# A change to a kernel

A Trainium2 kernel in Tile for eight cores. Each change is traced through the code before it is run; then its result is given, and at the end why.

## The inputs

From the reference program:

~~~python
kernel_name = 'mk_sandwich_d1_jaxref_r4_9863d5'
~~~

The reference program's inputs, by name, type and shape, before any split over the cores:

~~~text
L0_attn_hidden_states: bfloat16 [2, 2048, 1024]
L0_attn_w_qkv: bfloat16 [1536, 1024]
L0_attn_b_qkv: bfloat16 [1536]
L0_attn_w_dense: bfloat16 [1024, 1024]
L0_attn_b_dense: bfloat16 [1024]
L0_ffn_W_base: bfloat16 [1024, 1024]
L0_ffn_b_base: bfloat16 [1024]
L0_ffn_W_router: bfloat16 [8, 1024]
L0_ffn_A: bfloat16 [8, 16, 1024]
L0_ffn_B: bfloat16 [8, 1024, 16]
~~~

## The kernel

This version passes the check below. Parts that the changes do not touch are left out, as marked.

~~~python
import functools
import itertools
import numpy as np
import ml_dtypes
from concourse import mybir
import concourse.bass as bass
from concourse.masks import make_identity
ACT = mybir.ActivationFunctionType
ALU = mybir.AluOpType
F32 = mybir.dt.float32
BF = mybir.dt.bfloat16
ALL8 = ("core_a", "core_b", "hbm")
EPS = 1e-5
SM_SCALE = 1.0 / 32.0
PACE = 0.55
# ... lines 16 to 50 left out
def kernel(tc, ins, outs):
# ... lines 52 to 58 left out
    G = [list(range(8))]
# ... lines 60 to 71 left out
    with (
        tc.tile_pool(name="const", bufs=1) as cst,
        tc.tile_pool(name="wts", bufs=1) as wts,
        tc.tile_pool(name="work", bufs=2) as wk,
        tc.tile_pool(name="pp", bufs=4) as ppool,
        tc.tile_pool(name="small", bufs=3) as sm,
        tc.tile_pool(name="psS", bufs=2, space=bass.MemoryType.PSUM) as psS,
        tc.tile_pool(name="psV", bufs=2, space=bass.MemoryType.PSUM) as psV,
        tc.tile_pool(name="psO", bufs=1, space=bass.MemoryType.PSUM) as psO,
    ):
# ... lines 82 to 89 left out
        with tc.collective(replica_groups=G, shared_outs=shared, sems=22) as cc:
            sems = list(cc.sems)
            def bcast(dst, src, pattern, acq):
                s = sems.pop(0)
# ... lines 94 to 106 left out
            xv = x_in[0].rearrange("(t jj c i) f -> c jj i t f", c=4, i=64, jj=2)
            def load_x(lo, hi):
                for jj in range(2):
                    nc.sync.dma_start(
                        out=xt[jj * 64 : jj * 64 + 64, lo:hi, :],
                        in_=xv[bass.ds(c_sp, 1), jj, :, lo:hi].rearrange("c i t f -> (c i) t f"),
# ... lines 113 to 116 left out
            nc.sync.dma_start(out=wnv[:, 0], in_=wv[:, 0])
            nc.sync.dma_start(out=VG[:, 0, :, :].rearrange("r p f -> p r f"), in_=zero[:].unsqueeze(1).broadcast_to([64, 8, 264]))
            brow = cst.tile([12, 128], BF, name="brow")
            bview = b_qkv[:].rearrange("(h k s d) -> h s k d", h=2, k=4, s=6, d=32)
            for h in range(2):
                nc.sync.dma_start(out=brow[h * 6 : h * 6 + 6, :].rearrange("o (k d) -> o k d", k=4), in_=bview[h])
            bv = cst.tile([1, 256], BF, name="bv")
            nc.sync.dma_start(
                out=bv[:].rearrange("o (k d) -> o k d", k=8),
                in_=b_qkv[:].rearrange("(o k s d) -> o s k d", o=1, k=8, s=6)[:, 5],
            )
            ones1 = cst.tile([1, 128], BF, name="ones1")
            nc.gpsimd.memset(ones1[:], 1.0)
            onesb = cst.tile([128, 128], BF, name="onesb")
            nc.gpsimd.memset(onesb[:], 1.0)
            euler = cst.tile([128, 1], F32, name="euler")
            nc.gpsimd.memset(euler[:], float(np.e))
            mhalf = cst.tile([128, 1], F32, name="mhalf")
            nc.gpsimd.memset(mhalf[:], -0.5)
            iota8 = cst.tile([128, 8], F32, name="iota8")
# ... lines 137 to 146 stand in the diff
                return get
            bank_a, bank_b, bank_all = banks("oA"), banks("oB"), banks("oA", "oB", "acc", "acc")
            def stage(n):
                return wk.tile([128, 1288], BF, tag="stage", name="stage", bufs=3)[:, :n]
            order = tc.manual_schedule()
            order.__enter__()
            def warm(n):
                ps = psS.tile([128, 1024], F32, tag="S", name="warm")
                for _ in range(n):
                    nc.tensor.matmul(ps[:, 0:320], lhsT=ident, rhs=ctab[:], start=True, stop=True)
            ptw = [None, None]
            for e in (1, 0):
                ptw[e] = psS.tile([128, 1024], F32, tag="S", name="ptw")[:].bitcast(BF)[:, 0:1024]
                for n in range(8):
                    nc.tensor.transpose(ptw[e][:, n * 96 : n * 96 + 96], w_nat[:, 2 * n + e, :], ident[0:96, 0:96])
            ev, od = (p[:, 0:768].rearrange("p (k s d) -> p s k d", k=8, s=3) for p in ptw)
            mkv = stage(512)
            nc.scalar.copy(out=mkv[:, 0:256].rearrange("p (k d) -> p k d", k=8), in_=od[:, 1])
            nc.vector.tensor_copy(out=mkv[:, 256:512].rearrange("p (k d) -> p k d", k=8), in_=od[:, 2])
# ... lines 166 to 195 left out
            def rstd_of(mv):
                r = sm.tile([128, 1], F32, tag="rstd", name="rstd")
                ve = sm.tile([128, 1], F32, tag="ve", name="ve")
                nc.vector.tensor_scalar(out=ve[:], in0=mv[:, 1:2], scalar1=EPS, scalar2=None, op0=ALU.add)
# ... lines 200 to 207 left out
            def scaled(dst, src, mr):
                nc.vector.tensor_scalar(
                    out=dst, in0=src, scalar1=mr[0], scalar2=mr[1][:], op0=ALU.subtract, op1=ALU.mult
# ... lines 211 to 225 left out
            class Rope:
                def __init__(self, dst3, ps, bias_cols, nblk, t, act):
                    self.dst3, self.ps, self.nblk, self.t = dst3, ps, nblk, t
                    self.qb = wk.tile([128, 512], BF, tag="qb", name="qb")[:, : 128 * nblk]
                    if act:
                        for b in range(nblk):
                            blk = slice(b * 128, b * 128 + 128)
                            nc.scalar.activation(
                                out=self.qb[:, blk], in_=ps[:, blk], func=ACT.Identity, bias=bias_cols[:, b : b + 1]
                            )
                    else:
                        nc.vector.tensor_tensor(
                            out=self.blocks(self.qb),
                            in0=self.blocks(ps),
                            in1=bias_cols.unsqueeze(2).broadcast_to([128, nblk, 128]),
                            op=ALU.add,
                        )
                def blocks(self, a):
                    return a.rearrange("p (b t) -> p b t", b=self.nblk)
                def turn(self):
                    nblk = self.nblk
                    nc.tensor.matmul(self.ps, lhsT=perm, rhs=self.qb, start=True, stop=True)
                    t1 = wk.tile([128, 512], BF, tag="t1", name="t1")[:, : 128 * nblk]
                    t2 = wk.tile([128, 512], BF, tag="t2", name="t2")[:, : 128 * nblk]
                    cos = rope[:, self.t, 0].unsqueeze(1).broadcast_to([128, nblk, 128])
                    sin = rope[:, self.t, 1].unsqueeze(1).broadcast_to([128, nblk, 128])
                    nc.vector.tensor_tensor(out=self.blocks(t1), in0=self.blocks(self.qb), in1=cos, op=ALU.mult)
                    nc.vector.tensor_tensor(out=self.blocks(t2), in0=self.blocks(self.ps), in1=sin, op=ALU.mult)
                    four = lambda a: a.rearrange("p (b j q) -> p b j q", b=nblk, j=2)
                    nc.vector.tensor_tensor(out=self.dst3, in0=four(t1), in1=four(t2), op=ALU.add)
            VGf = VG[:, :, :, :].rearrange("r b p f -> (r b) p f")
            src_dv, src_sp = [], []
            for r in range(4):
                for eng, c, b4, dst in ((nc.vector, c_dv, b4_dv, src_dv), (nc.sync, c_sp, b4_sp, src_sp)):
                    if r == 0:
                        dst.append(eng.snap((b4 + c) * 9 + 1))
                    else:
# ... lines 263 to 276 stand in the diff
                    nc.vector.bn_stats(out=st[:, n, :], in_=xt[:, t, half(n)])
                return moments(st)
            def norm_scale(t, mr):
                xn = wk.tile([128, 1024], BF, tag="xn", name="xn")
                scaled(xn[:], xt[:, t, :], mr)
                return xn
# ... lines 283 to 289 stand in the diff
                for h in range(2):
                    for k in range(8):
                        nc.tensor.matmul(
                            bank[:, h * 128 : h * 128 + 128],
                            lhsT=WKV[:, k, h * 128 : h * 128 + 128],
                            rhs=xT[:, k, :],
                            start=(k == 0),
                            stop=(k == 7),
                        )
                    yield 0.53
                kown = wk.tile([128, 2, 2, 64], BF, tag="kown", name="kown")
                kdst3 = kown[:].rearrange("p j h q -> p h j q")
                if act:
                    turn = Rope(kdst3, bank[:, 0:256], biasT[:, 8:10], 2, t, act)
                vps = ps(F32, 256) if act else bank[:, 256:512]
                for k in range(8):
                    nc.tensor.matmul(vps, lhsT=xT[:, k, :], rhs=WKV[:, k, 256:512], start=(k == 0), stop=False)
                    if k == 3:
                        if act:
                            turn.turn()
# ... lines 310 to 312 left out
                if not act:
                    turn = Rope(kdst3, bank[:, 0:256], biasT[:, 8:10], 2, t, act)
                kdst = KGv[:, :, 1 + 2 * t : 3 + 2 * t, :].rearrange("p r b f -> p r (b f)")
                ksend = lambda: bcast(kdst, kown[:].rearrange("p j h q -> p (j h q)"), "R p f -> S p R f", kdst)
                if act:
                    ksend()
                vown = wk.tile([128, 8, 33], BF, tag="vown", name="vown")
                nc.gpsimd.memset(vown[:, :, 32:33], 1.0)
                vsrc = vps.rearrange("p (k d) -> p k d", k=8)
                if act:
                    nc.scalar.copy(out=vown[:, :, 0:32], in_=vsrc)
                else:
                    nc.vector.tensor_copy(out=vown[:, :, 0:32], in_=vsrc)
                vdst = VG[:, 1 + 2 * t : 3 + 2 * t, :, :].rearrange("r b p f -> r (b p) f")
                def rest():
                    if not act:
                        turn.turn()
                        ksend()
                    bcast(vdst, vown[:].rearrange("p k d -> p (k d)"), "R p f -> S R p f", vdst)
                    sent.add(t)
# ... lines 333 to 339 stand in the diff
                vd = wts.tile([128, 2, 2, 264], BF, name="Vd%d" % t)
                for r in range(4):
                    nc.vector.tensor_copy(out=kd[:, :, :, r, :], in_=KG[:, bass.ds(src_dv[r] + 2 * t, 2)])
                    nc.sync.dma_start(
                        out=vd[(r % 2) * 64 : (r % 2) * 64 + 64, :, r // 2, :],
                        in_=VGf[bass.ds(src_sp[r] + 2 * t, 2)].rearrange("b p f -> p b f"),
                    )
                for i in range(2):
                    Kd[2 * t + i] = kd[:, i]
                    Vd[2 * t + i] = vd[:, i]
                if t < 2:
                    nc.vector.tensor_copy(
                        out=KX[:, :, t, :],
                        in_=KG[:, bass.ds((b4_dv + 3) * 9 + 2 + 2 * t, 1)].rearrange("p b h k -> p (b h) k"),
                    )
                todo = (
                    ((VX56[0:64], row3 + is3 * 2), (VX56[64:128], row3 + 2), (VX7[0:64], row3 + 2)),
                    ((VX7[64:128], row3 + is3 * 4),),
                )
# ... lines 359 to 381 left out
            def tail_weights(ps):
                yield ("gap", 4)
                wd_nat, wb_nat, a_nat, r_nat, bb_nat = (nat[k] for k in ("wd_nat", "wb_nat", "a_nat", "r_nat", "bb_nat"))
                md = stage(1024)
                pt = ps(BF, 1024)
                for n in range(8):
                    nc.tensor.transpose(
                        pt[:, n * 128 : n * 128 + 128], wd_nat[:, n].rearrange("p k d -> p (k d)"), ident
                    )
                nc.vector.tensor_copy(out=md, in_=pt)
                yield 0.5
                bcast(WD[:], md, "R p f -> S p R f", WD[:])
                yield ("gap", 1)
                mf = stage(1288)
                pt = ps(BF, 1024)
                for n in range(8):
                    nc.tensor.transpose(pt[:, n * 128 : n * 128 + 128], wb_nat[:, n], ident)
                nc.vector.tensor_copy(out=mf[:, 0:1024], in_=pt)
                yield 0.5
                yield ("gap", 1)
                pt = ps(BF, 1024)
                nc.tensor.transpose(pt[:, 0:128], a_nat[:], ident)
                nc.tensor.transpose(pt[:, 128:136], r_nat[:], ident[0:8, 0:8])
                nc.tensor.transpose(pt[:, 136:264], bb_nat[:].rearrange("p e r -> p (e r)"), ident)
                nc.vector.tensor_copy(out=mf[:, 1024:1288], in_=pt[:, 0:264])
                yield 0.2
                bcast(WF[:], mf, "R p f -> S p R f", WF[:])
                yield ("gap", 6)
                sent.add("weights")
            QT = [wts.tile([128, 2, 2, 4, 64], BF, name="QT%d" % t) for t in range(4)]
            def project_half(t, h, ps, act=False):
                bank = ps(F32, 512)
                for blk in range(4):
                    c0 = (h * 4 + blk) * 128
                    for k in range(8):
                        nc.tensor.matmul(
                            bank[:, blk * 128 : blk * 128 + 128],
                            lhsT=WQ[:, k, c0 : c0 + 128],
                            rhs=xnT[t][:, k, :],
# ... lines 421 to 431 stand in the diff
            def attention(slots, maxima=None):
                todo = []
                step = 0
                def flush(upto):
                    while todo and todo[0][0] <= upto:
                        todo.pop(0)[1]()
                for j in slots:
                    t, jj = j // 2, j % 2
                    if jj == 0:
                        ctxT[t] = wk.tile([128, 8, 128], BF, tag="ctxT", name="ctxT", bufs=4)
                    yield ("slot", j)
                    mrow = maxima(j) if maxima is not None else None
                    for u in range(2):
                        tiles = [(j, 0), (j, 1)] + [(i, a) for i in range(max(0, j - 3), j) for a in range(2)]
                        if j == 5 or j == 7:
                            tiles.append("x")
                        if j == 6:
                            tiles.append("x6")
                        grp = Group(j, u, len(tiles))
                        diag = None
                        for n, tl in enumerate(tiles):
                            if tl == "x6" and mrow is None:
                                part = (PX[u][64:128], VX56[64:128])
                            else:
                                part = scores(j, u, tl, mrow)
                                step += 1
                            last = n == len(tiles) - 1
                            if n == 0:
                                diag = part
                            else:
                                todo.append((step + 2, functools.partial(grp.weigh, *part)))
                            if last:
                                todo.append((step + 2, functools.partial(grp.weigh, *diag)))
                                todo.append((step + 2, grp.normalise))
                                todo.append((step + 4, grp.transpose))
                            flush(step)
                            yield None
                flush(step + 9)
            def scores(j, u, tl, mrow):
                t, jj = j // 2, j % 2
                q = QT[t]
                S = psS.tile([128, 1024], F32, tag="S", name="S")
                krows = slice(0, 128)
                if mrow is None and spent[0] < WARM:
                    n = int((WARM - spent[0]) * 1950)
                    nc.tensor.matmul(S[:, 0:n], lhsT=ident, rhs=WKV[:, 0, 0:n], start=True, stop=True)
                spent[0] = 0.0
                if mrow is not None and tl == "x" and j == 5:
# ... lines 480 to 482 left out
                last = mrow is None
                for h in range(2):
                    for bk in range(2):
# ... lines 486 to 488 left out
                        rhs = q[rows, jj, h].rearrange("p b q -> p (b q)")
                        if tl == "x" and j == 5 or tl == "x6":
                            mine = slice(64, 128) if tl == "x6" else slice(0, 64)
                            nc.tensor.matmul(o[mine], lhsT=KX[rows, h, 0, :], rhs=rhs, start=True, stop=last)
                            if mrow is None:
                                rhs6 = QT[3][rows, 0, h].rearrange("p b q -> p (b q)")
                                nc.tensor.matmul(o[64:128], lhsT=KX[rows, h, 0, :], rhs=rhs6, start=True, stop=True)
                        elif tl == "x":
                            nc.tensor.matmul(
                                o, lhsT=KX[rows, h].rearrange("p n k -> p (n k)"), rhs=rhs, start=True, stop=last
                            )
                        else:
                            i, a = tl
                            lk = Kd[i][rows, h, 2 * a : 2 * a + 2, :].rearrange("p r k -> p (r k)")
                            nc.tensor.matmul(o, lhsT=lk, rhs=rhs, start=True, stop=last)
                        if mrow is not None:
                            for p in range(2):
                                g = bk * 4 + h * 2 + p
                                nc.tensor.matmul(
                                    S[krows, g * 128 : g * 128 + 128],
                                    lhsT=SEL[0][:, g, krows],
# ... lines 510 to 514 left out
                if mrow is not None:
# ... lines 516 to 518 left out
                if tl == "x" and j == 5 and mrow is None:
# ... lines 520 to 541 left out
                return P[:], Vd[tl[0]][:, tl[1], :]
            class Group:
# ... lines 544 to 546 left out
                def weigh(self, P, V):
                    if self.bank is None:
# ... lines 549 to 559 left out
                                    start=(self.n == 0 and h == 0 and bk == 0 and p == 0),
                                    stop=(self.n == self.count - 1),
                                    skip_group_check=True,
                                )
                    self.n += 1
                def normalise(self):
                    rec = REC[:, 2 * self.j + self.u, :].unsqueeze(2)
                    nc.vector.reciprocal(out=rec, in_=self.acc[:, :, 32:33])
                    self.cn = wk.tile([128, 8, 32], BF, tag="cn", name="cn")
                    nc.vector.tensor_tensor(
                        out=self.cn[:], in0=self.acc[:, :, 0:32], in1=rec.broadcast_to([128, 8, 32]), op=ALU.mult
                    )
                def transpose(self):
                    t, jj = self.j // 2, self.j % 2
                    pt = self.bank[:, 264:392].bitcast(BF)
                    cf = self.cn[:].rearrange("p g d -> p (g d)")
                    for h in range(2):
                        nc.tensor.transpose(pt[:, h * 128 : h * 128 + 128], cf[:, h * 128 : h * 128 + 128], ident)
                    dst = ctxT[t][:].rearrange("p (h u e) t -> p u h e t", h=2, u=2)[:, self.u]
                    nc.vector.tensor_copy(
# ... lines 580 to 586 stand in the diff
                for u in range(2):
                    mneg = sm.tile([128, 8], F32, tag="mneg", name="mneg")
                    for bk in range(2):
                        rows = slice(32 * (2 * u + bk), 32 * (2 * u + bk) + 32)
                        for h in range(2):
                            for p in range(2):
                                g = bk * 4 + h * 2 + p
                                lq = QT[t][rows, jj, h, 2 * p : 2 * p + 2, :].rearrange("p e q -> p (e q)")
                                S = psS.tile([128, 1024], F32, tag="S", name="S")
                                win = list(range(max(0, j - 3), j + 1))
                                for n, i in enumerate(win):
                                    o = S[:, n * 256 : n * 256 + 256]
                                    rk = Kd[i][rows, h, :, :].rearrange("p r k -> p (r k)")
                                    nc.tensor.matmul(o, lhsT=lq, rhs=rk, start=True, stop=False)
                                    nc.tensor.matmul(o, lhsT=ones1[:], rhs=VM[i], start=False, stop=(i != j))
                                    if i == j:
                                        nc.tensor.matmul(
                                            o[:, 0:64], lhsT=ident, rhs=cmask, start=False, stop=True, skip_group_check=True
                                        )
                                m2 = sm.tile([128, 2], F32, tag="m2", name="m2")
# ... lines 607 to 627 left out
                    out_.append(mT)
                return out_
            def route(hp):
# ... lines 631 to 641 left out
                yield ("gap", 2)
                ep = sm.tile([128, 1], F32, tag="ep", name="ep")
                nc.vector.tensor_scalar(out=ep[:], in0=ee[:], scalar1=1.0, scalar2=0.5, op0=ALU.add, op1=ALU.mult)
# ... lines 645 to 652 left out
                        op0=ALU.is_equal, op1=ALU.mult,
                    )
                nc.vector.tensor_tensor(out=g1[:], in0=g1[:], in1=g2[:], op=ALU.add)
                hw = sm.tile([128, 128], BF, tag="hw", name="hw", bufs=2)
                nc.vector.tensor_tensor(
                    out=hw[:].rearrange("p (e r) -> p e r", e=8),
                    in0=lg[:, 0:128].rearrange("p (e r) -> p e r", e=8),
                    in1=g1[:].unsqueeze(2).broadcast_to([128, 8, 16]),
                    op=ALU.mult,
                )
                return hw
            def post(t, fin, ps_):
                y = wk.tile([128, 1024], BF, tag="y", name="y")
                st = stats()
                for n in range(2):
                    ps = ps_(F32, 512)
                    for k in range(8):
                        nc.tensor.matmul(ps, lhsT=ctxT[t][:, k, :], rhs=WD[:, k, half(n)], start=(k == 0), stop=(k == 7))
                        if k % 2:
# ... lines 672 to 678 stand in the diff
                scaled(yn[:], y[:], mr)
                x1 = wk.tile([128, 1024], BF, tag="x1", name="x1")
                nc.vector.tensor_tensor(out=x1[:], in0=yn[:], in1=xt[:, t, :], op=ALU.add)
                yield ("gap", 1)
                st = stats()
                for n in range(2):
                    nc.vector.bn_stats(out=st[:, n, :], in_=x1[:, half(n)])
                mr = moments(st)
                yield ("gap", 3)
                xn = wk.tile([128, 1024], BF, tag="xn", name="xn")
                scaled(xn[:], x1[:], mr)
                yield ("gap", 2)
                xT = wk.tile([128, 8, 128], BF, tag="x1T", name="x1T")
                transposed(xT[:], xn[:], ps_(BF, 1024))
                yield 0.5
                yield ("gap", 2)
                hp = ps_(F32, 136)
                for k in range(8):
                    nc.tensor.matmul(hp, lhsT=xT[:, k, :], rhs=WF[:, k, 1024:1160], start=(k == 0), stop=(k == 7))
                yield 0.5
                gate = route(hp)
                next(gate)
                y2 = wk.tile([128, 1024], BF, tag="y", name="y")
                st = stats()
                for n in range(2):
                    ps = ps_(F32, 512)
                    for k in range(8):
                        nc.tensor.matmul(ps, lhsT=xT[:, k, :], rhs=WF[:, k, half(n)], start=(k == 0), stop=False)
                        if k % 2:
                            yield 0.53
# ... lines 709 to 726 stand in the diff
                scaled(yn[:], y2[:], mr)
                fin.append(wk.tile([128, 1024], BF, tag="fin", name="fin"))
                nc.vector.tensor_tensor(out=fin[0][:], in0=yn[:], in1=x1[:], op=ALU.add)
            def post_last(t, fin, between):
                ps_all = banks("acc", "acc")
                def shift_of(mr):
                    b = sm.tile([128, 1], F32, tag="shift", name="shift")
                    nc.vector.tensor_scalar(
                        out=b[:], in0=mr[0], scalar1=mr[1][:], scalar2=-1.0, op0=ALU.mult, op1=ALU.mult
                    )
                    return b
                S = psS.tile([128, 1024], F32, tag="S", name="S")
                st = stats()
                for n in range(2):
                    for k in range(8):
                        nc.tensor.matmul(S[:, half(n)], lhsT=ctxT[t][:, k, :], rhs=WD[:, k, half(n)], start=(k == 0), stop=False)
                    nc.tensor.matmul(S[:, half(n)], lhsT=ones1[:], rhs=bd_b[0:1, half(n)], start=False, stop=True)
                    nc.vector.bn_stats(out=st[:, n, :], in_=S[:, half(n)])
                    yield 1.9
                warm(14)
                mr = moments(st)
                z = wk.tile([128, 1024], BF, tag="y", name="y")
                st = stats()
                for n in range(2):
                    nc.vector.scalar_tensor_tensor(
                        out=z[:, half(n)], in0=S[:, half(n)], scalar=mr[1][:], in1=xt[:, t, half(n)], op0=ALU.mult, op1=ALU.add
                    )
                    nc.vector.bn_stats(out=st[:, n, :], in_=z[:, half(n)])
                b1 = shift_of(mr)
                mr = moments(st)
                warm(14)
                yield 1.9
                xn = wk.tile([128, 1024], BF, tag="xn", name="xn")
                for n in range(2):
                    scaled(xn[:, half(n)], z[:, half(n)], mr)
                xT = wk.tile([128, 8, 128], BF, tag="x1T", name="x1T")
                transposed(xT[:], xn[:], ps_all(BF, 1024), act=True)
                hp = ps_all(F32, 136)
                for k in range(8):
                    nc.tensor.matmul(hp, lhsT=xT[:, k, :], rhs=WF[:, k, 1024:1160], start=(k == 0), stop=(k == 7))
                S = psS.tile([128, 1024], F32, tag="S", name="S")
                for n in range(2):
                    for k in range(8):
                        nc.tensor.matmul(S[:, half(n)], lhsT=xT[:, k, :], rhs=WF[:, k, half(n)], start=(k == 0), stop=False)
                    nc.tensor.matmul(S[:, half(n)], lhsT=ones1[:], rhs=bb_b[0:1, half(n)], start=False, stop=False)
                hw = yield from route(hp)
                x1 = wk.tile([128, 1024], BF, tag="x1", name="x1")
                nc.vector.tensor_scalar(out=x1[:], in0=z[:], scalar1=b1[:], scalar2=None, op0=ALU.add)
# ... lines 775 to 784 left out
                    nc.vector.bn_stats(out=st[:, n, :], in_=S[:, half(n)])
                mr = moments(st)
                b2 = shift_of(mr)
                yn = wk.tile([128, 1024], BF, tag="yn", name="yn")
                f = wk.tile([128, 1024], BF, tag="fin", name="fin")
                nc.scalar.activation(
                    out=yn[:, half(1)], in_=S[:, half(1)], func=ACT.Identity, scale=mr[1][:], bias=b2[:]
                )
                nc.vector.scalar_tensor_tensor(
                    out=yn[:, half(0)], in0=S[:, half(0)], scalar=mr[1][:], in1=x1[:, half(0)], op0=ALU.mult, op1=ALU.add
                )
                nc.vector.tensor_scalar(out=f[:, half(0)], in0=yn[:, half(0)], scalar1=b2[:], scalar2=None, op0=ALU.add)
                nc.vector.tensor_tensor(out=f[:, half(1)], in0=yn[:, half(1)], in1=x1[:, half(1)], op=ALU.add)
                fin.append(f)
            def store(t):
                for b in range(2):
                    ov = out[b].rearrange("(j c i) f -> j c i f", c=4, i=64)
                    for jj in range(2):
                        nc.sync.dma_start(
# ... lines 804 to 811 stand in the diff
                store(t)
            def finish_last(t, between):
                fin = []
                yield from post_last(t, fin, between)
                for n in range(2):
                    bcast(OL[n][:, :, :], fin[0][:, half(n)], "R p f -> S R p f", OL[n][:, :, :])
                for n in range(2):
                    for b in range(2):
                        ov = out[b].rearrange("(j c i) f -> j c i f", c=4, i=64)
                        for jj in range(2):
                            (nc.sync if jj else nc.scalar).dma_start(
                                out=ov[2 * t + jj, :, :, half(n)], in_=OL[n][4 * b : 4 * b + 4, jj * 64 : jj * 64 + 64, :]
                            )
            def drain(g):
                for _ in g:
# ... lines 827 to 880 stand in the diff
            behind(kown0[0:1, 0, 0, 0:1], xt[0:1, 2, 0:1], xt[64:65, 2, 0:1], rope[0:1, 2, 0, 0:1])
            load_x(2, 4)
            load_rope(2, 4)
            gather(0)
# ... lines 885 to 912 stand in the diff
                nc.vector.tensor_reduce(out=rr[:, 0:1], in_=recf, axis=mybir.AxisListType.X, op=ALU.min)
                nc.vector.tensor_reduce(out=rr[:, 1:2], in_=recf, axis=mybir.AxisListType.X, op=ALU.max)
                bad = sm.tile([128, 2], BF, tag="bad", name="bad")
                nc.vector.tensor_scalar(
                    out=bad[:, 0:1], in0=rr[:, 0:1], scalar1=SAFE_LO, scalar2=0.0, op0=ALU.is_ge, op1=ALU.is_equal
                )
                nc.vector.tensor_scalar(
                    out=bad[:, 1:2], in0=rr[:, 1:2], scalar1=SAFE_HI, scalar2=0.0, op0=ALU.is_le, op1=ALU.is_equal
                )
                fps = bank_a(F32, 2)
                nc.tensor.matmul(fps, lhsT=onesb[:], rhs=bad[:], start=True, stop=True)
                fl = sm.tile([128, 16], BF, tag="fl", name="fl")
                nc.gpsimd.memset(fl[:], 0.0)
                nc.vector.tensor_copy(out=fl[:, 0:2], in_=fps)
                bcast(FL[:], fl[:], "R p f -> S p R f", FL[:])
                fsum = sm.tile([128, 1], F32, tag="fsum", name="fsum")
                nc.vector.tensor_reduce(
                    out=fsum[:], in_=FL[:].rearrange("p r f -> p (r f)"), axis=mybir.AxisListType.X, op=ALU.add
                )
                flag = sm.tile([128, 1], mybir.dt.int32, tag="flag", name="flag")
                nc.vector.tensor_copy(out=flag[:], in_=fsum[:])
# ... lines 934 to 952 stand in the diff
            with tc.If(unsafe > 0):
                SEL[0] = stage(1024)[0:16, :].rearrange("p (g m) -> p g m", g=8)
                nc.sync.dma_start(out=SEL[0], in_=sel_dram[:, :, :])
                VMa, VMb = stage(1024)[0:1, :], stage(1288)[0:1, :]
                VM = [(VMa, VMb)[i // 4][:, (i % 4) * 256 : (i % 4) * 256 + 256] for i in range(8)]
                VMX = VMb[:, 1024:1280]
                for i in range(8):
                    pt = bank_a(BF, 256)
                    for a in range(2):
                        nc.tensor.transpose(pt[0:1, a * 128 : a * 128 + 128], Vd[i][:, a, 32:33], ident)
                    nc.vector.tensor_scalar(
                        out=VM[i], in0=pt[0:1, :], scalar1=-1.0, scalar2=1e30, op0=ALU.add, op1=ALU.mult
                    )
                pt = bank_a(BF, 256)
                for n, vx in enumerate((VX56, VX7)):
                    nc.tensor.transpose(pt[0:1, n * 128 : n * 128 + 128], vx[:, 32:33], ident)
                nc.vector.tensor_scalar(
                    out=VMX, in0=pt[0:1, :], scalar1=-1.0, scalar2=1e30, op0=ALU.add, op1=ALU.mult
                )
                again, total = sems.pop(0), 0
                for t in range(4):
                    drain(attention((2 * t, 2 * t + 1), row_maxima))
                    fin = []
                    drain(post(t, fin, bank_ab))
# ... lines 977 to 982 left out
~~~

## The check

Each version is built for the chip and then run in the instruction-level simulator with its race detector on. The run must end, and the outputs must be finite and agree with the reference within bounds. A version can fail by a data race, a semaphore race, a deadlock, NaN or inf, wrong values, a read of memory that it has not written, or a refusal by the build. The simulator fills memory that was never written with NaN and refuses most reads of bytes that still belong to an earlier tile. Tile gives a tile its slot at its first write; tiles of one tag take their slots in the order in which the code first writes them, while other ready work may be reordered; a deadlock over slots is found when the kernel is built. The race detector takes semaphore waits and drains, with what follows from them, as order. Queue order serves between TensorE's matmuls and transposes, except in the row-tile case below; on another engine it does not order a compute instruction's write after an earlier compute instruction's read, whatever the distance. It also counts as data races, when nothing orders them, two engines on one PSUM bank and 32-partition quadrant, reads included; two matmuls from different row tiles of one tiling mode into one bank and quadrant; and two Pool instructions in which different Q7 cores both read or both write the same 16 partitions, the cores being counted from each operand's start partition. A wait on an engine's compute instruction covers its earlier compute instructions. Most reads of SBUF or PSUM bytes last written under another tensor's name are refused, padding included.

## Change 1, to the kernel above

~~~diff
--- before.py
+++ after.py
@@ -137,10 +137,14 @@
             for e in range(8):
                 nc.gpsimd.memset(iota8[:, e : e + 1], float(e))
             nc.gpsimd.memset(KGv[:, :, 0, :], 0.0)
+            pend, clock, last_tag = [], [0], [None]
             def banks(*tags):
                 turn = itertools.cycle(tags)
                 def get(dt_, n):
                     tag = next(turn)
+                    while any(p[2] == tag for p in pend):
+                        pend.pop(0)[1]()
+                    last_tag[0] = tag
                     t_ = (psV if tag == "acc" else psO).tile([128, 512], F32, tag=tag, name="p_" + tag)
                     return t_[:].bitcast(dt_)[:, :n] if dt_ != F32 else t_[:, :n]
                 get.skip = lambda: next(turn)
@@ -263,14 +267,16 @@
                         dst.append(eng.snap((b4 + (c + r) % 4) * 9 + (c + r) // 4))
             is3 = nc.sync.snap((c_sp + 1) // 4)
             row3 = nc.sync.snap((b4_sp + 3) * 9)
-            xnT, Kd, Vd = [], {}, {}
+            sent, turned = set(), set()
+            xnT, Kd, Vd = {}, {}, {}
             KX = wts.tile([128, 2, 2, 64], BF, name="KX")
             VX56 = wts.tile([128, 264], BF, name="VX56")
             VX7 = wts.tile([128, 264], BF, name="VX7")
-            pend = []
-            def settle():
-                while pend:
-                    pend.pop(0)()
+            def later(f):
+                pend.append((clock[0] + 2, f, last_tag[0]))
+            def settle(every=False):
+                while pend and (every or pend[0][0] <= clock[0]):
+                    pend.pop(0)[1]()
             def norm_stats(t):
                 st = stats()
                 for n in range(2):
@@ -283,7 +289,7 @@
             def norm_turn(t, xn, ps, act=False):
                 xT = wts.tile([128, 8, 128], BF, name="xnT%d" % t)
                 transposed(xT[:], xn[:], ps(BF, 1024), act)
-                xnT.append(xT)
+                xnT[t] = xT
             def piece(t, ps, act=False):
                 xT = xnT[t]
                 bank = ps(F32, 512)
@@ -333,7 +339,7 @@
                 if act:
                     rest()
                 else:
-                    pend.append(rest)
+                    later(rest)
                 return kown
             def gather(t):
                 kd = wts.tile([128, 2, 2, 4, 64], BF, name="Kd%d" % t)
@@ -421,11 +427,9 @@
                             start=(k == 0),
                             stop=(k == 7),
                         )
-                    if blk == 1:
-                        settle()
                     yield 0.53
                 turn = Rope(QT[t][:, :, h].rearrange("p j b q -> p b j q"), bank, biasT[:, 4 * h : 4 * h + 4], 4, t, act)
-                pend.append(turn.turn)
+                later(lambda: (turn.turn(), turned.add((t, h))))
             PX = [wts.tile([128, 1024], BF, name="PX%d" % u) for u in range(2)]
             REC = wts.tile([128, 16, 8], F32, name="REC")
             ctxT = {}
@@ -580,7 +584,7 @@
                         out=dst[:, :, :, jj * 64 : jj * 64 + 64], in_=pt.rearrange("p (h e q) -> p h e q", h=2, e=2)
                     )
                     done.add((self.j, self.u))
-            done, SEL, spent, sent = set(), [None], [0.0], set()
+            done, SEL, spent = set(), [None], [0.0]
             def row_maxima(j):
                 t, jj = j // 2, j % 2
                 out_ = []
@@ -672,7 +676,7 @@
                             yield 0.53
                     nc.vector.tensor_tensor(out=y[:, half(n)], in0=ps, in1=bd_b[:, half(n)], op=ALU.add)
                     nc.vector.bn_stats(out=st[:, n, :], in_=y[:, half(n)])
-                    yield ("gap", 1)
+                    yield ("gap", n)
                 mr = moments(st)
                 yield ("gap", 2)
                 yn = wk.tile([128, 1024], BF, tag="yn", name="yn")
@@ -709,18 +713,18 @@
                         if n == 0 and k == 5:
                             hw = run(gate)
                     if n == 0:
-                        yield ("gap", 1)
+                        yield ("hold", 1)
                         pt = ps_(BF, 128)
                         nc.tensor.transpose(pt, hw[:], ident)
                         hwT = sm.tile([128, 128], BF, tag="hwT", name="hwT", bufs=2)
                         nc.vector.tensor_copy(out=hwT[:], in_=pt)
                         ps_.skip()
-                        yield ("gap", 2)
+                        yield ("hold", 2)
                     nc.tensor.matmul(ps, lhsT=hwT[:], rhs=WF[:, 4 * n : 4 * n + 4, 1160:1288], start=False, stop=True)
                     nc.vector.tensor_tensor(out=y2[:, half(n)], in0=ps, in1=bb_b[:, half(n)], op=ALU.add)
                     nc.vector.bn_stats(out=st[:, n, :], in_=y2[:, half(n)])
-                    yield 0.22
-                    yield ("gap", 1)
+                    yield 0.27
+                yield ("gap", 1)
                 mr = moments(st)
                 yield ("gap", 2)
                 yn = wk.tile([128, 1024], BF, tag="yn", name="yn")
@@ -804,8 +808,9 @@
                             out=ov[2 * t + jj], in_=OB[t][4 * b : 4 * b + 4, jj * 64 : jj * 64 + 64, :]
                         )
             def finish(t, ps):
-                while not {(2 * t + jj, u) for jj in range(2) for u in range(2)} <= done:
+                while "weights" not in sent or not {(2 * t + jj, u) for jj in range(2) for u in range(2)} <= done:
                     yield ("gap", 1)
+                yield ("gap", 1)
                 fin = []
                 yield from post(t, fin, ps)
                 bcast(OB[t][:, :, :], fin[0][:], "R p f -> S R p f", OB[t][:, :, :])
@@ -827,54 +832,53 @@
                     pass
             class Thread:
                 def __init__(self, *parts):
-                    self.parts, self.sleep = list(parts), 0
-                def advance(self, keep=0):
-                    while len(self.parts) > keep:
+                    self.parts, self.sleep, self.hold = list(parts), 0, False
+                def advance(self):
+                    while self.parts:
                         try:
                             got = next(self.parts[0])
                         except StopIteration:
                             self.parts.pop(0)
+                            self.hold = False
                             continue
                         if isinstance(got, tuple):
                             self.sleep = got[1]
+                            self.hold = got[0] == "hold"
                             return None
+                        self.hold = True
                         return got
+                    self.sleep = 1 << 30
                     return None
             def gathers():
                 yield ("gap", 2)
                 gather(1)
+                yield ("gap", 0)
                 for t in (2, 3):
                     while t not in sent:
                         yield ("gap", 1)
                     yield ("gap", 7)
                     gather(t)
-                    yield 0.01
+                    yield ("gap", 0)
             def run(g):
                 while True:
                     try:
                         next(g)
                     except StopIteration as stop:
                         return stop.value
-            def early(ps):
-                for t in (2, 3):
-                    mr = norm_stats(t)
-                    yield from project_half(t - 1, 0, ps)
-                    xn = norm_scale(t, mr)
-                    yield from project_half(t - 1, 1, ps)
-                    yield ("gap", 1)
-                    norm_turn(t, xn, ps)
-                    settle()
-                    yield 0.75
-                    yield ("gap", 2)
-                    yield from piece(t, ps)
-                    if t == 2:
-                        continue
+            def queries(t, ps):
                 for h in range(2):
-                    yield from project_half(3, h, ps)
-                yield ("gap", 1)
-                settle()
-                yield ("gap", 1)
-                yield from tail_weights(ps)
+                    yield from project_half(t, h, ps)
+                    yield ("gap", 0)
+            def keys(t, ps):
+                mr = norm_stats(t)
+                yield ("gap", 2)
+                xn = norm_scale(t, mr)
+                yield ("gap", 2)
+                norm_turn(t, xn, ps)
+                yield 0.5
+                yield ("gap", 2)
+                yield from piece(t, ps)
+                yield ("gap", 0)
             warm(8)
             norm_turn(0, norm_scale(0, norm_stats(0)), bank_all, True)
             kown0 = run(piece(0, bank_all, True))
@@ -885,28 +889,44 @@
             run(project_half(0, 0, bank_all, True))
             run(project_half(0, 1, bank_all, True))
             mr1 = norm_stats(1)
-            settle()
+            settle(True)
             norm_turn(1, norm_scale(1, mr1), bank_all, True)
             run(piece(1, bank_all, True))
             load_tail()
             bank_ab = banks("oA", "oB")
-            thread_a = Thread(early(bank_ab), finish(0, bank_ab), finish(1, bank_ab), finish(2, bank_ab))
-            thread_c = Thread(gathers())
-            threads = (thread_a, thread_c)
-            credit = 0.0
-            for got in attention(range(8)):
-                if got is not None:
-                    continue
-                credit = min(credit + PACE, 1.0)
+            threads = [
+                Thread(gathers()),
+                Thread(queries(1, bank_ab), keys(2, bank_ab), tail_weights(bank_ab), queries(2, bank_ab)),
+                Thread(finish(0, bank_ab)),
+                Thread(keys(3, bank_ab), queries(3, bank_ab)),
+                Thread(finish(1, bank_ab)),
+                Thread(finish(2, bank_ab)),
+            ]
+            def advance_all(credit):
                 for th in threads:
                     th.sleep -= 1
+                settle()
                 for th in threads:
+                    if holder[0] not in (None, th):
+                        continue
                     while credit > 0 and th.sleep <= 0:
                         cost = th.advance()
+                        holder[0] = th if th.hold else None
                         if cost is None:
                             break
                         credit -= cost
                         spent[0] += cost
+                return credit
+            credit, holder = 0.0, [None]
+            for got in attention(range(8)):
+                if got is not None:
+                    while got[1] not in Kd or len(turned) < 2 * (got[1] // 2 + 1):
+                        print("forced", got, len(turned), list(Kd))
+                        clock[0] += 1
+                        advance_all(0.6)
+                    continue
+                clock[0] += 1
+                credit = advance_all(min(credit + PACE, 1.0))
             def check_range():
                 rr = sm.tile([128, 2], F32, tag="rr", name="rr")
                 recf = REC[:].rearrange("p n g -> p (n g)")
@@ -934,19 +954,17 @@
                 flags.append(flag)
             flags = []
             last = finish_last(3, check_range)
-            tail = [last, thread_a]
-            while tail:
-                for th in list(tail):
-                    if th is last:
-                        try:
-                            next(th)
-                        except StopIteration:
-                            tail.remove(th)
-                    else:
-                        for _ in range(3):
-                            th.advance()
-                        if not th.parts:
-                            tail.remove(th)
+            rest = True
+            while last is not None or rest:
+                if last is not None:
+                    try:
+                        next(last)
+                    except StopIteration:
+                        last = None
+                rest = any(th.parts for th in threads)
+                for _ in range(3):
+                    clock[0] += 1
+                    advance_all(0.6)
             flag = flags[0]
             order.__exit__(None, None, None)
             unsafe = nc.values_load(flag[0:1, 0:1], min_val=0, max_val=4096)
~~~

### Trace

1. The diff, hunk by hunk.
- `banks`: adds shared `pend`, `clock`, `last_tag`; a `get` flushes pending items recorded under its own PSUM tag ("oA", "oB", "acc").
- `later`/`settle`: timed queue (clock + 2); `sent`, `turned` added; `xnT` becomes a dict.
- `norm_turn`: `xnT[t] = xT`. `piece`: `later(rest)`.
- `project_half`: drops its inner `settle()`, records `turned.add((t, h))` after the turn.
- `done, SEL, spent`: `sent` moves earlier.
- `post`: gaps changed, two become "hold", yield 0.22 becomes 0.27.
- `finish`: also waits for "weights".
- `Thread`, `gathers`, `queries`, `keys`: `early` is split into parts, with a `hold` flag.
- Main loop: six threads, a `holder`, and a guard at each ("slot", j).
- Tail loop: drains all threads beside `last`.

2. PSUM tags. Could a pending Rope still need a bank that a later tile takes over? `while any(p[2] == tag for p in pend): pend.pop(0)[1]()` runs the pending turn before the new `tile`. The recorded tag is `last_tag[0]`; between a bank's `get` and `later`, every printed yield in `project_half` and `piece` is 0.53, which sets `self.hold = True`, so no other thread calls `get`. Items popped by `settle` call no `get`. With "oA" and "oB" at most one item per tag is pending. Closed.

3. `qb` has two buffers. A third Rope first takes a bank, which flushes the item on that tag, so one pending `qb` plus the new one are live. Before attention, the two `act` halves are turned by `settle(True)` ahead of piece 1. Closed by that same flush.

4. `sent` and semaphores. `rest` ends in `sent.add(t)`, and `gathers` tests it before `gather(2)` and `gather(3)`. `gather(1)` has no test, but `piece(1, bank_all, True)` calls `rest()` at once. The printed number of `bcast` calls does not change, so `sems.pop(0)` hands out the same count. No fault found there.

5. The guard. `len(turned) < 2 * (got[1] // 2 + 1)` counts pairs without looking at which t they hold. `queries(2)` stands last in thread 2, behind `tail_weights`; `queries(3)` stands in another thread, behind `keys(3)`. Question: can slot 4 see six pairs that are t = 0, 1, 3? The loop has to be run.

6. Steps of attention before each slot. Each `u` has 2 + 2·min(3, j) tiles, plus one for j ≥ 5. So j = 0 takes 4 steps, j = 1 takes 8, j = 2 takes 12, j = 3 takes 16. Slot 4 is yielded after 4 + 8 + 12 + 16 = 40 steps.

7. First trips, credit 0.55 per step, `turned` = {(0,0),(0,1)}.
- Step 1: `gathers` takes ("gap", 2). Thread 2 runs two blocks of half (1,0): 0.55 − 0.53 − 0.53 = −0.51, and it is holder.
- Step 2: 0.04, one block, −0.49. Step 3: 0.06, last block, −0.47; `gathers` is skipped because thread 2 holds.
- Step 4: 0.08, Rope, `later` due at clock 6, ("gap", 0), holder None. Credit is still positive, so thread 4 runs `norm_stats(3)` and sleeps 2. Thus `keys(3)` has started beside thread 2.
- Step 5: `gathers` runs `gather(1)`, since the holder is free at its turn. Correction to any reading that puts it at step 3: the holder delays it. It is still before slot 2 at step 12.
- Steps 5 to 8: half (1,1); its Rope is due at clock 10. Step 8: thread 4 runs `norm_scale(3)` into `xn`.
- Step 9: thread 2 enters `keys(2)`. Step 10: `turned` has four pairs, and thread 4 runs `norm_turn(3)`.

8. Middle trips. Some lines of `piece` (310 to 312) are left out; two 0.53 yields in the V part are assumed, and the margin is judged in step 11.
- Step 11: thread 2 runs `norm_scale(2)`. Two `xn` buffers suffice, since the `xn` of t = 3 was consumed at step 10.
- Steps 12 to 15: `piece(3)` with thread 4 holding.
- Step 16: thread 2 runs `norm_turn(2)` and sleeps 2; thread 4 ends `keys(3)` and begins half (3,0). Its `get` of "oB" flushes `rest` of t = 3.
- Step 19: Rope of (3,0), due at 21. Steps 20 to 23: `piece(2)`, thread 2 holding. At step 23 thread 4 starts half (3,1), and ends it at step 27, due at 29.
- Step 28: `gathers` finds 2 in `sent` and takes ("gap", 7); thread 2 enters `tail_weights` with ("gap", 4).
- Step 29: `settle` runs (3,1). `turned` = {(0,0),(0,1),(1,0),(1,1),(3,0),(3,1)}, which is six.

9. Towards slot 4.
- Step 32: first bank of transposes, `bcast` of WD, gap 1. Step 33: second. Step 34: third, `bcast` of WF, then ("gap", 6).
- Step 35: `gather(2)` puts 4 and 5 into `Kd`.
- Step 40: `sent.add("weights")`, and thread 2 enters `queries(2)`; only the first blocks of half (2,0) are issued. `QT[2]` is written solely by `turn.turn` with `dst3 = QT[t][:, :, h]...`, so nothing has written it.

10. Slot 4. `got[1] not in Kd` is false, and `len(turned) < 6` is false with six pairs. The guard does not force. The next step calls `scores(4, 0, (4, 0), None)`, with `q = QT[t]`, t = 2, and `rhs = q[rows, jj, h]...` as moving operand of `nc.tensor.matmul(o, lhsT=lk, rhs=rhs, ...)`. In the code's order this read stands before any write of that tile, so no dependency can make it wait for the later turn. The bytes were never written under the name `QT2`.

11. Does the unseen part matter? With one V yield less per piece, thread 2 reaches `tail_weights` a few steps earlier. The tail's gaps 4 + 1 + 1 + 6 still cost 12 steps, then eight blocks of 0.53 cost about eight steps at 0.55, then the two-clock delay. To be turned by step 40, `tail_weights` would have to start near step 17, before `piece(2)` can end. With more yields everything is later; a forced trip then stops as soon as six pairs exist, and the pairs of t = 3 arrive well before those of t = 2. The finding stands.

12. Slots 5 to 7, briefly. At j = 5 the "x" tile reads `QT[3]`, turned at steps 21 and 29, so that read closes. Slot 6 needs eight pairs, which requires t = 2.

13. `post` and the holds. `pt` and `ps` take different tags, and "hold" keeps `holder[0]` on the thread while `ps` is open, so no other thread takes its bank. The gap after n = 0 of the first matmul comes after `tensor_tensor` and `bn_stats` have consumed the bank and `y`. `finish` waits for "weights" before reading WD and WF. No slot cycle is visible.

14. Weighing. The only fault found is the read of `QT[2]` at slot 4 before its first write. It lies in the emitted order and so holds on every schedule. The forecast is a read of memory that was never written.

Verdict before the run: it reads memory that it has not written, or goes out of bounds (chance of passing: 6 in 100).

### Result

The version read memory that it had not written, or went out of bounds.

~~~text
concourse.bass_interp.WorkerFailure: Worker process crashed during simulation: 2 (exit code 1), 3 (exit code 1), 5 (exit code 1), 8 (exit code 1)
Worker 2 raised RuntimeError: Attempt to read data for sbuf tensor QT2_226 (id: 35) accessed memory that's uninitialized
(The other workers' errors are in this exception's `raised`, and on stderr.)
~~~

## Trying a fix

Step 10 found it: worker 2's `QT_226` is `QT[2]`, read at slot 4 while six pairs of t = 0, 1, 3 satisfy the count. The guard must name the pairs. Slot 5 has the same gap, since its "x" tile also reads `QT[3]`.

~~~diff
--- before.py
+++ after.py
@@ -921,5 +921,5 @@
             for got in attention(range(8)):
                 if got is not None:
-                    while got[1] not in Kd or len(turned) < 2 * (got[1] // 2 + 1):
+                    while got[1] not in Kd or not {(got[1] // 2 + (got[1] == 5), h) for h in range(2)} <= turned:
                         print("forced", got, len(turned), list(Kd))
                         clock[0] += 1
~~~

Slot 4 now forces trips until both turns of t = 2 are emitted. Slot 5 requires t = 3, and t = 2 already stands from slot 4. Every requested pair has a `queries` part or an initial projection, so the loop ends. The forced trips move `finish(0)` earlier against attention; two-buffer tags such as `x1` with several `post` parts in flight could hide a slot deadlock or race. The counted steps leave room, so passing is likelier. Chance of passing: 77 in 100.

The patched version passed the check.

The tensor that the message names is `QT2_226`, not `QT_226`. The run confirms that naming the pairs closes the read; the patched version was not run on a chip. The patch cures the fault and keeps the threads, timed queue and holds of change 1, giving up only some interleaving at slot 4, where attention now waits for the turns. By the trace's count the t = 3 pairs are turned before slot 4, so the `(got[1] == 5)` term guards against other paces.

## Why change 1 failed

The deciding rule is the check's: a matmul's read of memory that the version has not written, as here, is refused. Before the change, one thread, `early`, issued the projections in order of t, so those of t = 2 came before those of t = 3. The change lets t = 3 overtake. On a chip (not run) the matmuls would take leftover SBUF bytes as queries, so the code itself is wrong.

The trace in hindsight. The cause was reached before the run; steps 5 and 10 decided it: a count of pairs that ignores t. Step 3 holds: `get` pops from the front of `pend` until no item of its own tag is left, so at most one pending `qb`, on the other tag, stays beside the new one, which fits the two buffers of `wk`. The step counts of 4, 8, 12 and 16, totalling 40, recount correctly. Steps 7 to 9 rest on `PACE`, and steps 8 and 9 also on the assumed yields in the left-out lines of `piece`, as step 8 says. The results settle that `QT[2]` was read unwritten and that the patched version passes; they do not show the exact clock of any thread.

To carry over. Where a change lets separate threads finish work out of order, check that a guard before a consumer tests the very items that consumer reads, since a count can be met by later items.
